# A change to a kernel

A Trainium2 kernel in raw Bass. Each change is traced through the code before it is run; then its result is given, and at the end why.

## The inputs

From the reference program:

~~~python
kernel_name = 'mk_audio_tower_d1_tok_audfeat512_r4_4b8731'
~~~

The reference program's inputs, by name, type and shape:

~~~text
x: float32 [32, 375, 128]
L0_tok_W: float32 [128, 128]
L0_tok_b: float32 [128]
L0_attn_Wu: float32 [384, 128]
L0_attn_bu: float32 [384]
L0_attn_Wv: float32 [384, 128]
L0_attn_bv: float32 [384]
L0_attn_Wo: float32 [128, 384]
L0_attn_bo: float32 [128]
L0_attn_Wp: float32 [128, 1]
L0_attn_bp: float32 [128]
L0_attn_Wl: float32 [3, 128, 128]
L0_attn_bl: float32 [3, 128]
L0_attn_Wr: float32 [384, 128]
L0_attn_br: float32 [384]
L0_ffn_Wg: float32 [128, 8]
L0_ffn_bg: float32 [8]
L0_ffn_W1: float32 [8, 128, 512]
L0_ffn_b1: float32 [8, 512]
L0_ffn_W2: float32 [8, 512, 128]
L0_ffn_b2: float32 [8, 128]
~~~

## The kernel

This version passes the check below. Parts that the changes do not touch are left out, as marked.

~~~python
from contextlib import ExitStack
import concourse.bass as bass
from concourse import mybir
F32 = mybir.dt.float32
F32R = mybir.dt.float32r
I32 = mybir.dt.int32
U32 = mybir.dt.uint32
ALU = mybir.AluOpType
ACT = mybir.ActivationFunctionType
P = 128
B, L, D = 32, 375, 128
K = 128
LO = L - K + 1
HALF = LO // 2
NB = 2
TOK = NB * LO
T = B // NB
PAIRS = T // 2
CH = 384
MC = CH // P
NE, FF = 8, 512
FC = FF // P
GROUPS = TOK // HALF
LN_EPS = 1e-5
SKEW = LO + HALF
LAGS = 512
Q = 64
QG = 4
GR = CH // QG
IT, GI = NE, GR // NE
M_TOK, M_L0, M_R, M_UVG, M_END = 0, 128, 512, 896, 1672
UVG = 2 * CH + NE
C_TOKB, C_WP, C_BP, C_BL, C_BR, C_BO, C_B2, C_END = 0, 1, 2, 3, 6, 9, 10, 18
def build(nc, x, feat, mats, wo, cols, rows, b1, w1, w2, out):
    h_dram = nc.dram_tensor("h_dram", [T, P, TOK], F32).ap()
    u_dram = nc.dram_tensor("u_dram", [T, P, MC, TOK], F32).ap()
    lag_dram = nc.dram_tensor("lag_dram", [CH, LAGS], F32).ap()
    o_dram = nc.dram_tensor("o_dram", [CH, B, LO], F32).ap()
    comb_dram = nc.dram_tensor("comb_dram", [2, NE * GROUPS, HALF], F32).ap()
    with ExitStack() as ctx:
        def sem(name):
            return ctx.enter_context(nc.semaphore(name))
        def in_sbuf(stack):
            return lambda name, shape, dt=F32: stack.enter_context(nc.sbuf_tensor(name, shape, dt))
        bank = [ctx.enter_context(nc.psum_tensor(f"bank{i}", [P, 512], F32)) for i in range(8)]
        sb = in_sbuf(ctx)
        wo_sb = sb("wo_sb", [P, MC, P])
        col_sb = sb("col_sb", [P, C_END])
        row_sb = sb("row_sb", [1, UVG])
# ... lines 50 to 63 left out
        r_ms = lb("r_ms", [P, LAGS])
        r_rms = lb("r_rms", [P, LAGS])
        w_layer = lb("w_layer", [P, P])
        b_layer = lb("b_layer", [P, 1])
        r_inv = lb("r_inv", [P, LAGS])
        r_g = lb("r_g", [P, LAGS])
        lag_sb = lb("lag_sb", [P, MC, LAGS])
        featT = lb("featT", [P, B])
        coef = lb("coef", [P, 3, B])
        pw = lb("pw", [P, 8, B])
        den = lb("den", [P, 7, B])
        tok_bias = lb("tok_bias", [P, 1])
        ee = [lb(f"ee{s}", [P, NB, LO - 1]) for s in range(2)]
        lag_stack.close()
        w1_hi = sb("w1_hi", [P, NE, FF], F32R)
        w1_lo = sb("w1_lo", [P, NE, FF], F32R)
        early = ExitStack()
        eb = in_sbuf(early)
        V = eb("V", [HALF, CH, 2, B])
        first = ExitStack()
        fb = in_sbuf(first)
        iota_i = fb("iota_i", [P, GROUPS, NE], I32)
        xt = [fb(f"xt{s}", [P, NB, L]) for s in range(2)]
        tn = [fb(f"tn{s}", [P, 3, NB]) for s in range(2)]
        sc = [fb(f"sc{s}", [P, NB, L]) for s in range(2)]
        ht = [fb(f"ht{s}", [P, TOK]) for s in range(2)]
        sq1 = [fb(f"sq1{s}", [P, TOK]) for s in range(2)]
        xc1 = [fb(f"xc1{s}", [P, TOK]) for s in range(2)]
        spread = [fb(f"spread{s}", [HALF, GROUPS, HALF]) for s in range(2)]
        rs_v, rs_y, rs_t = (fb(n, [HALF, 2 * GROUPS]) for n in ("rs_v", "rs_y", "rs_t"))
        rs_half = fb("rs_half", [HALF, 2 * GROUPS], I32)
        xn1 = [fb(f"xn1{s}", [P, TOK]) for s in range(2)]
        hl1 = [[fb(f"hl1{par}{s}", [P, 2, TOK], F32R) for s in range(2)] for par in range(2)]
        ut = [fb(f"ut{s}", [P, MC, TOK]) for s in range(2)]
        uvg_hi = fb("uvg_hi", [P, UVG], F32R)
        uvg_lo = fb("uvg_lo", [P, UVG], F32R)
        mat_sb = fb("mat_sb", [P, M_END])
        first.close()
        third = ExitStack()
        hb = in_sbuf(third)
        TR = 6
        skew = [hb(f"skew{r}", [P, QG, Q + Q + SKEW]) for r in range(TR)]
        ot = [hb(f"ot{q}", [P, 4, LO]) for q in range(3)]
        vst = [hb(f"vst{q}", [HALF, 16, 2, B]) for q in range(3)]
        w1_raw = hb("w1_raw", [P, FF])
        b1_raw = row_sb[:, 0:FF]
        third.close()
        early.close()
        w2_hi = sb("w2_hi", [P, NE, FF], F32R)
        w2_lo = sb("w2_lo", [P, NE, FF], F32R)
        w2_raw = [sb(f"w2_raw{k}", [P, FF]) for k in range(2)]
        uu0, hh0 = sb("uu0", [P, MC, TOK]), sb("hh0", [P, TOK])
        uu = [uu0, sb("uu1", [P, MC, TOK])]
        oo = [sb(f"oo{s}", [P, MC, TOK]) for s in range(2)]
        hh = [hh0, sb("hh1", [P, TOK])]
        h2 = [sb(f"h2{s}", [P, TOK]) for s in range(2)]
        centre_r = sb("centre_r", [P, P], F32R)
        mean_r = sb("mean_r", [P, P], F32R)
        h2_hi = sb("h2_hi", [P, TOK], F32R)
        h2_lo = sb("h2_lo", [P, TOK], F32R)
        sq2 = sb("sq2", [P, TOK])
        sq2_hi = sb("sq2_hi", [P, TOK], F32R)
        sq2_lo = sb("sq2_lo", [P, TOK], F32R)
        lnv2 = sb("lnv2", [P, TOK])
        y02 = sb("y02", [P, TOK])
        ys2 = sb("ys2", [P, TOK])
        nt2 = sb("nt2", [P, TOK])
        xn2 = sb("xn2", [P, TOK])
        hl3 = [sb(f"hl3{s}", [P, 2, TOK], F32R) for s in range(2)]
        lg = sb("lg", [HALF, GROUPS, NE])
        top = sb("top", [HALF, GROUPS, 8])
        topi = sb("topi", [HALF, GROUPS, 8], U32)
        topf = sb("topf", [HALF, GROUPS, 8])
        turn = sb("turn", [P, 1])
        gap = sb("gap", [HALF, GROUPS])
        ed = sb("ed", [HALF, GROUPS])
        es = sb("es", [HALF, GROUPS])
        pr = sb("pr", [HALF, 2, GROUPS])
        oh = sb("oh", [HALF, 2, GROUPS, NE])
        comb = sb("comb", [HALF, NE, GROUPS])
        cT = sb("cT", [NE * GROUPS, HALF])
        cb = [sb(f"cb{s}", [P, NE, TOK]) for s in range(2)]
        NR = 4
        hid_hi = [sb(f"hid_hi{r}", [P, TOK], F32R) for r in range(NR)]
        hid_lo = [sb(f"hid_lo{r}", [P, TOK], F32R) for r in range(NR)]
        scaled = [sb(f"scaled{r}", [P, TOK]) for r in range(2)]
        acc = [sb(f"acc{s}", [P, TOK]) for s in range(2)]
        wo_in = sem("wo_in")
# ... lines 152 to 158 left out
        lag_add, lag_inv, lag_g, lag_mm = sem("lag_add"), sem("lag_inv"), sem("lag_g"), sem("lag_mm")
        lag_out, lag_stored = sem("lag_out"), sem("lag_stored")
        x_in = [sem(f"x_in{s}") for s in range(2)]
        conv_steps, conv_done = sem("conv_steps"), sem("conv_done")
# ... lines 163 to 165 left out
        hi_done, lo_done = sem("hi_done"), sem("lo_done")
        stored1 = [sem(f"stored1{s}") for s in range(2)]
        uv_mm, uv_act = sem("uv_mm"), sem("uv_act")
        u_stored = [sem(f"u_stored{s}") for s in range(2)]
        skew_in = [sem(f"skew_in{r}") for r in range(TR)]
        v_staged = sem("v_staged")
# ... lines 172 to 190 left out
        H_CR, XN_CR, XC_CR, UV_CR, UM_CR, EV_CR, W_CR, DMA_CR = 4, 2, 2, 4, 14, 4, 1, 16
        RS = 12
        def m(a, n):
            return mat_sb[:, a:a + n]
        def col(c):
            return col_sb[:, c:c + 1]
        block = ctx.enter_context(nc.Block())
        @block.sync
        def _(sp):
            for s in range(2):
                sp.sem_inc(stored1[s], DMA_CR)
                sp.sem_inc(u_stored[s], DMA_CR)
            for q in range(3):
                sp.sem_inc(o_stored[q], DMA_CR)
            sp.dma_start(mat_sb[:], mats).then_inc(mats_in, 16)
            sp.dma_start(wo_sb[:], wo).then_inc(wo_in, 16)
# ... lines 207 to 211 left out
            def store_h(g):
                for s in range(2):
                    t = 2 * g + s
                    sp.wait_ge(h_done, H_CR + 2 * t + 2)
                    sp.dma_start(h_dram[bass.ds(t, 1)].rearrange("a p n -> (a p) n"), ht[s][:]).then_inc(stored1[s], 16)
            with sp.Fori(0, PAIRS - 1) as g:
                for s in range(2):
                    t = 2 * g + s
                    sp.wait_ge(conv_done, 2 * t + 2)
                    sp.dma_start(xt[s][:], x[:, bass.ds(NB * (t + 2), NB), :]).then_inc(x_in[s], 16)
                store_h(g)
            store_h(PAIRS - 1)
            sp.wait_ge(lag_out, MC)
            sp.dma_start(lag_dram.rearrange("(m p) n -> p m n", p=P), lag_sb[:]).then_inc(lag_stored, 16)
            sp.wait_ge(lag_stored, 16)
            def load_skew(g, r):
                if r % 4 == 0:
                    n, width, dst = Q, SKEW + Q, skew[r % TR][0:Q, :, Q:Q + SKEW + Q]
                else:
                    n, width = Q // 2, SKEW + Q + Q // 2
                    dst = skew[r % TR][Q:Q + n, :, 0:width]
                src = bass.AP(lag_dram.tensor, lag_dram.offset + QG * g * LAGS, [[1, n], [LAGS, QG], [1, width]])
                sp.dma_start(dst, src).then_inc(skew_in[r % TR], 16)
            def load_w1(e):
                sp.dma_start(w1_raw[:], w1[:, bass.ds(e, 1)].rearrange("p a n -> p (a n)")).then_inc(w1_in, 16)
                sp.dma_start(b1_raw, b1[bass.ds(e, 1), :]).then_inc(w1_in, 16)
            def load_w2(i):
                for k in range(2):
                    sp.dma_start(w2_raw[k][:], w2[:, bass.ds(2 * i - NE + k, 1)].rearrange("p a n -> p (a n)")
                                 ).then_inc(w2_in[k], 16)
            o_groups = o_dram.rearrange("(n q c) b l -> n (c b) q l", q=4, c=QG)
            sp.wait_ge(lo_done, T)
            for s in range(2):
                sp.wait_ge(stored1[s], DMA_CR + 16 * PAIRS)
            for r in range(TR):
                if r == 4:
                    for s in range(2):
                        sp.wait_ge(u_stored[s], DMA_CR + 16 * PAIRS)
                    sp.wait_ge(uv_mm, UM_CR + 7 * T)
                load_skew(r, r)
            load_w1(0)
            def toeplitz(i, more, second=False):
                for q in range(3):
                    if second and q == 1:
                        sp.wait_ge(v_staged, 12)
                        if not isinstance(i, int):
                            sp.wait_ge(w2_lo_done, 2 * i - NE + W_CR)
                        load_w2(i)
                    for r in range(4 * q, 4 * q + 4):
                        if more or r < GI - TR:
                            g = GI * i + r
                            sp.wait_ge(toep_mm, g + 1)
                            load_skew(g + TR, (r + TR) % GI)
                    sp.wait_ge(toep_out, EV_CR + GI * i + 4 * q + 4)
                    sp.dma_start(o_groups[bass.ds(3 * i + q, 1)].rearrange("a p q l -> (a p) q l"), ot[q][:]
                                 ).then_inc(o_stored[q], 16)
                if more:
                    sp.wait_ge(w1_mm, i + 1)
                    load_w1(i + 1)
            def load_uh(t, s):
                sp.dma_start(uu[s][:], u_dram[bass.ds(t, 1)].rearrange("a p m n -> (a p) m n")).then_inc(uoh_in[s], 16)
                sp.dma_start(hh[s][:], h_dram[bass.ds(t, 1)].rearrange("a p n -> (a p) n")).then_inc(uoh_in[s], 16)
            def load_o(t, s):
                for c in range(MC):
                    sp.dma_start(oo[s][:, c].rearrange("p (b l) -> p b l", b=NB),
                                 o_dram[P * c:P * c + P, bass.ds(NB * t, NB), :]).then_inc(uoh_in[s], 16)
# ... lines 278 to 284 left out
            for q in range(3):
                sp.wait_ge(o_stored[q], DMA_CR + 16 * IT)
            def load_uoh(t, s):
                load_uh(t, s)
                load_o(t, s)
            def spread_comb(t, s, i):
                if not (isinstance(t, int) and t < 2):
                    sp.wait_ge(scaled_done, NE * (t - 1))
                sp.wait_ge(cT_done, t + 1)
                sp.dma_start(comb_dram[s], cT[:]).then_inc(comb_stored[s], 16)
                sp.wait_ge(comb_stored[s], 16 * i + 16)
                flat = bass.AP(comb_dram.tensor, comb_dram.offset + s * NE * TOK, [[0, P], [1, NE * TOK]])
                sp.dma_start(cb[s][:].rearrange("p e n -> p (e n)"), flat).then_inc(cb_in[s], 16)
# ... lines 298 to 302 left out
            def tiles(i, prep_last, load):
                for s in range(2):
                    t = 2 * i + s
                    if load:
                        sp.wait_ge(att_done, t + 1)
                        sp.wait_ge(h2_done, t + 1)
                        load_uoh(t + 2, s)
                    if s == 0 or prep_last:
                        spread_comb(t + 1, 1 - s, i if s == 0 else i + 1)
                    sp.wait_ge(added, NE * t + NE)
                    sp.dma_start(out[:, bass.ds(t, 1), :].rearrange("p a n -> p (a n)"), acc[s][:]
                                 ).then_inc(out_stored[s], 16)
            tiles(0, True, True)
            with sp.Fori(1, PAIRS - 1) as i:
                tiles(i, True, True)
            tiles(PAIRS - 1, False, False)
            for s in range(2):
                sp.wait_ge(out_stored[s], 16 * PAIRS)
        @block.gpsimd
        def _(pool):
# ... lines 323 to 331 left out
            pool.affine_select(out=ident[:], in_=ident[:], compare_op=ALU.not_equal, fill=1.0,
                               base=0, pattern=[[-1, P]], channel_multiplier=1).then_inc(consts, 1)
            pool.iota(idx_i[:], pattern=[[-1, LAGS]], base=LO - 1, channel_multiplier=0).then_inc(iota_done, 1)
            pool.iota(iota_i[:], pattern=[[0, GROUPS], [1, NE]], base=0, channel_multiplier=0).then_inc(iota_done, 1)
            def scale_h(g):
                for s in range(2):
                    t = 2 * g + s
                    pool.wait_ge(conv_done, 2 * t + 2)
                    pool.wait_ge(stored1[s], 16 * g + DMA_CR)
                    pool.wait_ge(xc_done, t + 1)
                    pool.tensor_tensor(ht[s][:].rearrange("p (b l) -> p b l", b=NB), sc[s][:, :, K - 1:L],
                                       tn[s][:, 2].unsqueeze(2).to_broadcast([P, NB, LO]), ALU.mult
                                       ).then_inc(h_done, 2)
            def stage_layer(l):
                pool.wait_ge(lag_h, l + 1)
                pool.tensor_copy(w_layer[:], mat_sb[:, bass.ds(P * l + M_L0, P)]).then_inc(lag_staged, 1)
                pool.tensor_copy(b_layer[:], col_sb[:, bass.ds(l + C_BL, 1)]).then_inc(lag_staged, 1)
            def pair(g, par, ahead=True):
                pool.wait_ge(rs_steps, RS * g + RS)
                for s in range(2):
                    rstd = rs_y[:, GROUPS * s:GROUPS * s + GROUPS].unsqueeze(2).to_broadcast([HALF, GROUPS, HALF])
                    diag = ident[0:HALF, 0:HALF].unsqueeze(1).to_broadcast([HALF, GROUPS, HALF])
                    pool.tensor_tensor(spread[s][:], diag, rstd, ALU.mult).then_inc(spread_done, 1)
                if ahead:
                    scale_h(g + 1)
                for s in range(2):
                    t = 2 * g + s
                    pool.wait_ge(xn_done, XN_CR + t + 1)
                    if not isinstance(g, int) or g > 0:
                        pool.wait_ge(uv_mm, 14 * g)
                    pool.tensor_tensor(hl1[par][s][:, 0], xn1[s][:], one_col[:].to_broadcast([P, TOK]), ALU.add
                                       ).then_inc(hi_done, 1)
            pool.wait_ge(mats_in, 16)
            pool.wait_ge(cols_in, 32)
            scale_h(0)
            scale_h(1)
            pair(0, 0, False)
            with pool.Fori(0, 3) as j:
                stage_layer(j)
                pair(2 * j + 1, 1)
                pair(2 * j + 2, 0)
            pair(PAIRS - 1, 1, False)
            pool.wait_ge(uv_act, UV_CR + 7 * T)
            for s in range(2):
                pool.wait_ge(u_stored[s], DMA_CR + 16 * PAIRS)
                pool.wait_ge(stored1[s], DMA_CR + 16 * PAIRS)
            def stage_v(i, first):
                for q in range(3):
                    if not first:
                        pool.wait_ge(toep_mm, GI * i + 4 * q + 4 - GI)
                    pool.tensor_copy(vst[q][:], V[:, bass.ds(48 * i + 16 * q, 16)]).then_inc(v_staged, 1)
            stage_v(0, True)
            with pool.Fori(1, IT) as i:
                stage_v(i, False)
            def gated(t, s, i):
                pool.wait_ge(uoh_in[s], 80 * (i + 1))
                for c in range(MC):
                    pool.tensor_tensor(uu[s][:, c], uu[s][:, c], oo[s][:, c], ALU.mult).then_inc(y_done, 1)
            def low_h2(t, s):
                pool.wait_ge(h2_hi_done, t + 1)
                pool.tensor_tensor(h2_lo[:], h2[s][:], h2_hi[:].bitcast(F32), ALU.subtract).then_inc(h2_lo_done, 1)
            def low_sq(t):
                pool.wait_ge(sq2_done, t + 1)
                pool.tensor_tensor(sq2_lo[:], sq2[:], sq2_hi[:].bitcast(F32), ALU.subtract).then_inc(sq2_lo_done, 1)
            def experts(t, s, i, more, first, prep=True):
                for e in range(NE):
                    if prep and e == 0:
                        low_sq(t + 1)
                    if more and e == NE - 1:
                        low_h2(t + 2, s)
                    pool.wait_ge(scaled_done, NE * t + e + 1)
                    if e == 0:
                        if not first:
                            pool.wait_ge(out_stored[s], 16 * i)
                        src = h2[s]
                    else:
                        pool.wait_ge(added, NE * t + e)
                        src = acc[s]
                    pool.tensor_tensor(acc[s][:], src[:], scaled[e % 2][:], ALU.add).then_inc(added, 1)
                    if e == 4 and more:
                        gated(t + 2, s, i + 1)
            gated(0, 0, 0)
            low_h2(0, 0)
            low_sq(0)
            gated(1, 1, 0)
            low_h2(1, 1)
            for s in range(2):
                experts(s, s, 0, True, True)
            with pool.Fori(1, PAIRS - 1) as i:
                for s in range(2):
                    experts(2 * i + s, s, i, True, False)
            for s in range(2):
                experts(T - 2 + s, s, PAIRS - 1, False, False, s == 0)
        @block.tensor
        def _(pe):
            def split_product(ps, w_hi_, w_lo_, a_hi, a_lo, start, stop):
                pe.matmul(ps, w_hi_, a_hi, start=start, stop=False)
                pe.matmul(ps, w_hi_, a_lo, start=False, stop=False)
                return pe.matmul(ps, w_lo_, a_hi, start=False, stop=stop)
# ... lines 431 to 434 left out
            NET = RB[1]
# ... lines 436 to 440 left out
            HU = UVG // 2
            for k in range(2):
                pe.matmul(UV[k][:, 0:HU], centre[:], m(M_UVG + k * HU, HU), start=True, stop=False)
                pe.matmul(UV[k][:, 0:HU], row_mean[:], row_sb[:, k * HU:(k + 1) * HU],
                          start=False, stop=True).then_inc(fold_mm, 1)
            def net_ms(l):
                pe.wait_ge(lag_sq, l + 1)
                pe.matmul(NET[:, 0:LAGS], mean_mat[:], r_sq[:], start=True, stop=True).then_inc(lag_ms, 1)
            def net_layer(l, g):
                pe.wait_ge(lag_g, l + 1)
                pe.wait_ge(lag_staged, 2 * l + 2)
                pe.wait_ge(xn_done, XN_CR + 2 * g + 2)
                pe.matmul(NET[:, 0:LAGS], w_layer[:], r_g[:], start=True, stop=True).then_inc(lag_mm, 1)
            def net_last():
                pe.wait_ge(lag_g, 4)
                pe.wait_ge(xn_done, XN_CR + T)
                for c in range(MC):
                    pe.matmul(bank[c][:, 0:LAGS], m(M_R + P * c, P), r_g[:], start=True, stop=True).then_inc(lag_r, 1)
            def centred(g):
                for s in range(2):
                    t = 2 * g + s
                    pe.wait_ge(h_done, H_CR + 2 * t + 2)
                    pe.wait_ge(xc_copied, t + 1)
                    pe.matmul(XC1[s][:, 0:TOK], centre[:], ht[s][:], start=True, stop=True).then_inc(xc_done, 1)
            def variance(g):
                for s in range(2):
                    t = 2 * g + s
                    pe.wait_ge(sq_done, t + 1)
                    for q in range(GROUPS):
                        c = GROUPS * s + q
                        mm = pe.matmul(RB[0][0:HALF, c:c + 1], sq1[s][:, HALF * q:HALF * q + HALF], mean_mat[:, 0:1],
                                       start=True, stop=True)
                    mm.then_inc(var_done, 1)
            def spread_rstd(g, copied=None):
                for s in range(2):
                    t = 2 * g + s
                    pe.wait_ge(spread_done, t + 1)
                    if s == 1 and copied is not None:
                        pe.wait_ge(lag_copied, copied)
                    for q in range(GROUPS):
                        mm = pe.matmul(RB[s][:, HALF * q:HALF * q + HALF], mean_mat[0:HALF, :], spread[s][:, q],
                                       start=True, stop=True)
                    mm.then_inc(rb_done, 1)
            def project(g, par, ahead=True, net=None, last=False, copied=None):
                for k in range(14):
                    if ahead and k == 8:
                        centred(g + 2)
                    if ahead and k == 10:
                        variance(g + 2)
                    if not last and k == 3:
                        spread_rstd(g + 1, copied)
                    if net is not None and k == 7:
                        net_layer(net, g + 1)
                    if net is not None and k == 9:
                        net_ms(net + 1)
                    if last and k == 2:
                        net_last()
                    s, c = k // 7, k % 7
                    t = 2 * g + s
                    hi, lo = hl1[par][s][:, 0], hl1[par][s][:, 1]
                    if c == 0:
                        pe.wait_ge(hi_done, t + 1)
                        pe.wait_ge(lo_done, t + 1)
                    pe.wait_ge(uv_act, 7 * t + c + 1)
                    ps = UV[(14 * par + k) % 4]
                    if c < MC:
                        split_product(ps[:, 0:TOK], uvg_hi[:, P * c:P * c + P], uvg_lo[:, P * c:P * c + P],
                                      hi, lo, True, True).then_inc(uv_mm, 1)
                    else:
                        q = c - MC
                        th, tl = hi[:, HALF * q:HALF * q + HALF], lo[:, HALF * q:HALF * q + HALF]
                        pe.matmul(ps[0:HALF, 0:CH], th, uvg_hi[:, CH:2 * CH], start=True, stop=False)
                        pe.matmul(ps[0:HALF, 0:CH], th, uvg_lo[:, CH:2 * CH], start=False, stop=False)
                        pe.matmul(ps[0:HALF, 0:CH], tl, uvg_hi[:, CH:2 * CH], start=False, stop=True
                                  ).then_inc(uv_mm, 1)
            net_ms(0)
            centred(0)
            variance(0)
            centred(1)
            spread_rstd(0, 1)
            variance(1)
            pe.wait_ge(tau_done, 1)
            pe.wait_ge(fold_lo, 3)
            with pe.Fori(0, 3) as j:
                project(2 * j, 0, copied=j + 1)
                project(2 * j + 1, 1, net=j)
            project(PAIRS - 2, 0, ahead=False, copied=4)
            project(PAIRS - 1, 1, ahead=False, last=True)
            pe.wait_ge(uv_act, UV_CR + 7 * T)
            pe.wait_ge(lag_out, MC)
            def toeplitz(i):
                for r in range(GI):
                    if r == GI // 2:
                        pe.wait_ge(w1_in, 32 * i + 32)
                        pe.wait_ge(w1_lo_done, i + W_CR)
                        pe.matmul(bank[4][:], centre[:], w1_raw[:], start=True, stop=False)
                        pe.matmul(bank[4][:], row_mean[:], b1_raw, start=False, stop=True).then_inc(w1_mm, 1)
                    pe.wait_ge(skew_ready, GI * i + r + 1)
                    pe.wait_ge(toep_out, GI * i + r + 1)
                    if r % 4 == 0:
                        pe.wait_ge(v_staged, 3 * i + r // 4 + 1)
                    ps = bank[r % 4]
                    for k in range(2):
                        for c in range(QG):
                            mm = pe.matmul(ps[32 * c:32 * c + 32, 0:LO],
                                           vst[r // 4][:, QG * (r % 4) + c, k, :],
                                           skew[r % TR][0:HALF, c, Q + HALF * k:Q + HALF * k + LO],
                                           start=k == 0, stop=k == 1, skip_group_check=True)
                    mm.then_inc(toep_mm, 1)
            with pe.Fori(0, IT) as i:
                toeplitz(i)
            pe.wait_ge(toep_out, EV_CR + GR)
            pe.wait_ge(w1_lo_done, W_CR + NE)
            pe.wait_ge(wo_in, 16)
            UP, DOWN, ATT, XC = bank[0:4], bank[4:6], bank[6], bank[7]
            def prep_att(t, s):
                if not (isinstance(t, int) and t < 1):
                    pe.wait_ge(cT_done, t)
                for c in range(MC):
                    pe.wait_ge(y_done, MC * t + c + 1)
                    mm = pe.matmul(ATT[:, 0:TOK], wo_sb[:, c], uu[s][:, c], start=c == 0, stop=c == MC - 1)
                mm.then_inc(att_done, 1)
            def prep_xc(t, s):
                if not (isinstance(t, int) and t < 1):
                    pe.wait_ge(xn2_done, t)
                if isinstance(t, int) and t == 0:
                    pe.wait_ge(exact_done, 2)
                pe.wait_ge(h2_hi_done, t + 1)
                pe.matmul(XC[:, 0:TOK], centre_r[:], h2_hi[:], start=True, stop=False)
                pe.wait_ge(h2_lo_done, t + 1)
                pe.matmul(XC[:, 0:TOK], centre_r[:], h2_lo[:], start=False, stop=True).then_inc(xc2, 1)
            def prep_var(t):
                pe.wait_ge(sq2_hi_done, t + 1)
                pe.matmul(ATT[:, 0:TOK], mean_r[:], sq2_hi[:], start=True, stop=False)
                pe.wait_ge(sq2_lo_done, t + 1)
                pe.matmul(ATT[:, 0:TOK], mean_r[:], sq2_lo[:], start=False, stop=True).then_inc(var2, 1)
            def prep_gate(t, s):
                pe.wait_ge(hi2, t + 1)
                pe.wait_ge(lo2, t + 1)
                for q in range(GROUPS):
                    th = hl3[s][:, 0, HALF * q:HALF * q + HALF]
                    tl = hl3[s][:, 1, HALF * q:HALF * q + HALF]
                    ps = ATT[0:HALF, 2 * NE * q:2 * NE * q + 2 * NE]
                    pe.matmul(ps, th, gate_hl[:].rearrange("p k e -> p (k e)"), start=True, stop=False)
                    mm = pe.matmul(ps[:, 0:NE], tl, gate_hl[:, 0], start=False, stop=True)
                mm.then_inc(gate_mm, 1)
            def prep_turn(t):
                pe.wait_ge(comb_done, t + 1)
                pe.transpose(ATT[0:NE * GROUPS, 64:64 + HALF], comb[:].rearrange("p e g -> p (e g)"),
                             ident[0:HALF, 0:HALF]).then_inc(combT, 1)
            def down(t, k):
                e, f = k // FC, k % FC
                j = NE * FC * t + k
                pe.wait_ge(hid_l, j + 1)
                if f == 0 and not (isinstance(t, int) and t == 0 and e < 2):
                    pe.wait_ge(scaled_done, NE * t + e - 1)
                w = slice(P * f, P * f + P)
                mm = split_product(DOWN[e % 2][:, 0:TOK], w2_hi[:, e, w], w2_lo[:, e, w],
                                   hid_hi[k % NR][:], hid_lo[k % NR][:], f == 0, f == FC - 1)
                mm.then_inc(down_mm, 1)
            def up(t, k, s):
                e, f = k // FC, k % FC
                if not (isinstance(t, int) and t == 0 and k < 4):
                    pe.wait_ge(hid_l, NE * FC * t + k - 3)
                split_product(UP[k % 4][:, 0:TOK], w1_hi[:, e, P * f:P * f + P], w1_lo[:, e, P * f:P * f + P],
                              hl3[s][:, 0], hl3[s][:, 1], True, True).then_inc(up_mm, 1)
            LAG = 3
            def tile(t, s, prep=True, first=False):
                d = 2 if first else 0
                for k in range(NE * FC):
# ... lines 611 to 626 left out
                    if k >= LAG:
                        down(t, k - LAG)
                    elif not first:
                        down(t - 1, NE * FC + k - LAG)
            prep_att(0, 0)
# ... lines 632 to 637 left out
            tile(1, 1)
            with pe.Fori(1, PAIRS - 1) as i:
                for s in range(2):
                    tile(2 * i + s, s)
            tile(T - 2, 0)
            tile(T - 1, 1, prep=False)
            for k in range(NE * FC - LAG, NE * FC):
                down(T - 1, k)
        @block.scalar
        def _(act):
            act.sem_inc(uv_act, UV_CR)
            act.sem_inc(toep_out, EV_CR)
            act.wait_ge(cols_in, 32)
            act.wait_ge(z_done, 1)
            act.wait_ge(coef_steps, 1)
            UV, NET = bank[4:8], bank[3]
            act.activation(coef[:, 0], UV[2][:, 0:B], ACT.Sigmoid, bias=tok_bias[:], scale=0.1).then_inc(tau_done, 1)
            HU = UVG // 2
            act.wait_ge(iota_done, 3)
            act.activation(r_h[:], idx_f[:], ACT.Identity, bias=col(C_BP), scale=col(C_WP)).then_inc(lag_h, 1)
            act.wait_ge(lag_h, 1)
            act.activation(r_sq[:], r_h[:], ACT.Square).then_inc(lag_sq, 1)
            for k in range(2):
                act.wait_ge(fold_mm, k + 1)
                act.activation(uvg_hi[:, k * HU:(k + 1) * HU], UV[k][:, 0:HU], ACT.Copy).then_inc(fold_hi, 1)
            act.activation(gate_hl[:, 0], UV[1][:, HU - NE:HU], ACT.Copy).then_inc(fold_hi, 1)
            def square(g, s):
                t = 2 * g + s
                act.wait_ge(xc_done, XC_CR + t + 1)
                act.wait_ge(xn_done, t + 1)
                act.activation(sq1[s][:], bank[s][:, 0:TOK], ACT.Square).then_inc(sq_done, 1)
                act.activation(xc1[s][:], bank[s][:, 0:TOK], ACT.Copy).then_inc(xc_copied, 1)
            def rms(l):
                act.wait_ge(lag_copied, l + 1)
                act.activation(r_rms[:], r_ms[:], ACT.Sqrt).then_inc(lag_rms, 1)
            def project(g, par, ahead=True, net=None, last=False):
                for k in range(14):
                    if ahead and k in (9, 9):
                        [square(g + 2, n) for n in range(2) if (9, 9)[n] == k]
                    if net is not None and k == 7:
                        act.wait_ge(lag_mm, net + 1)
                        act.activation(r_h[:], NET[:, 0:LAGS], ACT.Identity, bias=b_layer[:]).then_inc(lag_h, 1)
                        act.wait_ge(lag_h, net + 2)
                        act.activation(r_sq[:], r_h[:], ACT.Square).then_inc(lag_sq, 1)
                    if last and k == 4:
                        for c in range(MC):
                            act.wait_ge(lag_r, c + 1)
                            act.activation(lag_sb[:, c], bank[c][:, 0:LAGS], ACT.Identity, bias=col(C_BR + c)
                                           ).then_inc(lag_out, 1)
                    s, c = k // 7, k % 7
                    t = 2 * g + s
                    ps = UV[(14 * par + k) % 4]
                    if c == 0:
                        act.wait_ge(u_stored[s], 16 * g + DMA_CR)
                    act.wait_ge(uv_mm, UM_CR + 7 * t + c + 1)
                    if c < MC:
                        act.activation(ut[s][:, c], ps[:, 0:TOK], ACT.Silu).then_inc(uv_act, 1)
                    else:
                        q = c - MC
                        act.activation(V[:, :, q % 2, bass.ds(NB * t + q // 2, 1)].rearrange("p c a -> p (c a)"),
                                       ps[0:HALF, 0:CH], ACT.Silu).then_inc(uv_act, 1)
                    if c == MC:
                        act.wait_ge(uv_act, UV_CR + 7 * t + MC)
                        act.dma_start(u_dram[bass.ds(t, 1)].rearrange("a p m n -> (a p) m n"), ut[s][:]
                                      ).then_inc(u_stored[s], 16)
            for s in range(2):
                square(0, s)
            rms(0)
            for s in range(2):
                square(1, s)
            with act.Fori(0, 3) as j:
                project(2 * j, 0)
                project(2 * j + 1, 1, net=j)
                rms(j + 1)
            project(PAIRS - 2, 0, ahead=False)
            project(PAIRS - 1, 1, ahead=False, last=True)
            def widen(i, r):
                b = skew[r % TR]
                act.wait_ge(skew_in[r % TR], 16 * (2 * i + r // TR) + 16)
                act.activation(b[Q + 32:P, :, 0:SKEW + Q], b[Q:Q + 32, :, 32:SKEW + Q + 32], ACT.Copy
                               ).then_inc(skew_wide, 1)
            def toeplitz(i, more, second=False):
                for r in range(GI):
                    if r % 4 == 0:
                        act.wait_ge(o_stored[r // 4], 16 * i + DMA_CR)
                    act.wait_ge(toep_mm, GI * i + r + 1)
                    act.activation(ot[r // 4][:, r % 4, ::-1], bank[r % 4][:, 0:LO], ACT.Copy).then_inc(toep_out, 1)
                    if r % 2 == 1:
                        if r + AHEAD < GI:
                            widen(i, r + AHEAD)
                        elif more:
                            widen(i + 1, r + AHEAD - GI)
                    if r == GI // 2:
                        act.wait_ge(w1_mm, i + 1)
                        act.activation(w1_hi[:, bass.ds(i, 1)].rearrange("p a n -> p (a n)"), bank[4][:], ACT.Copy
                                       ).then_inc(w1_hi_done, 1)
                    if second and r in (8, 10):
                        k = (r - 8) // 2
                        act.wait_ge(w2_in[k], 16 * (i - IT // 2) + 16)
                        act.activation(w2_hi[:, bass.ds(2 * i - NE + k, 1)].rearrange("p a n -> p (a n)"), w2_raw[k][:],
                                       ACT.Copy).then_inc(w2_hi_done, 1)
            for s in range(2):
                act.wait_ge(u_stored[s], DMA_CR + 16 * PAIRS)
            AHEAD = 4
            widen(0, 1)
            widen(0, 3)
            with act.Fori(0, IT // 2) as i:
                toeplitz(i, True)
            with act.Fori(IT // 2, IT - 1) as i:
                toeplitz(i, True, True)
            toeplitz(IT - 1, False, True)
            ATT, XC = bank[6], bank[7]
            def prep_h2_hi(t, s):
                act.wait_ge(h2_done, t + 1)
                act.activation(h2_hi[:], h2[s][:], ACT.Copy).then_inc(h2_hi_done, 1)
            def prep_sq(t):
                act.wait_ge(xc2, t + 1)
                act.activation(sq2_hi[:], XC[:, 0:TOK], ACT.Square).then_inc(sq2_hi_done, 1)
                if not (isinstance(t, int) and t < 1):
                    act.wait_ge(sq2_lo_done, t)
                act.activation(sq2[:], XC[:, 0:TOK], ACT.Square).then_inc(sq2_done, 1)
            def prep_rstd(t):
                act.wait_ge(var2, t + 1)
                act.activation(lnv2[:], ATT[:, 0:TOK], ACT.Ln, bias=eps_col[:]).then_inc(ln2, 1)
                act.wait_ge(ln2, t + 1)
                if not (isinstance(t, int) and t < 1):
                    act.wait_ge(xn2_done, t)
                act.activation(y02[:], lnv2[:], ACT.Exp, scale=-0.5).then_inc(y0s, 1)
                act.wait_ge(y0s, t + 1)
                act.activation(ys2[:], y02[:], ACT.Square).then_inc(yss, 1)
            def prep_hi(t, s):
                act.wait_ge(xn2_done, t + 1)
                if not (isinstance(t, int) and t < 2):
                    act.wait_ge(up_mm, NE * FC * (t - 1))
                act.activation(hl3[s][:, 0], xn2[:], ACT.Copy, bias=1.0).then_inc(hi2, 1)
            def prep_exp(t):
                act.wait_ge(gate_steps, 2 * t + 2)
                act.activation(ed[:], gap[:], ACT.Exp).then_inc(gap_exp, 1)
            def tile(t, s, prep, first=False):
                d = 2 if first else 0
                for k in range(NE * FC):
# ... lines 779 to 792 left out
                    act.wait_ge(up_mm, j + 1)
                    if not (isinstance(t, int) and t == 0 and k < NR):
                        act.wait_ge(down_mm, j - NR + 1)
                    act.activation(hid_hi[k % NR][:], bank[k % 4][:, 0:TOK], ACT.Relu).then_inc(hid_h, 1)
# ... lines 797 to 804 left out
            tile(1, 1, True)
            with act.Fori(1, PAIRS - 1) as i:
                for s in range(2):
                    tile(2 * i + s, s, True)
# ... lines 809 to 811 left out
        def _(dve):
# ... lines 813 to 822 left out
            def step(ins):
                nonlocal n
                n += 1
                ins.then_inc(coef_steps, 1)
                dve.wait_ge(coef_steps, n)
            dve.wait_ge(tau_done, 1)
            tau = coef[:, 0]
            step(dve.tensor_tensor(pw[:, 1], tau, tau, ALU.mult))
            step(dve.tensor_scalar(den[:, 0], tau, 1.0, None, ALU.add))
            for j in range(1, 7):
                step(dve.scalar_tensor_tensor(den[:, j], pw[:, j], 1.0, den[:, j - 1], ALU.add, ALU.mult))
                step(dve.tensor_tensor(pw[:, j + 1], pw[:, j], pw[:, j], ALU.mult))
            step(dve.tensor_scalar(coef[:, 1], pw[:, 7], -1.0, None, ALU.mult))
            step(dve.reciprocal(coef[:, 2], den[:, 6]))
            def net_copy(l):
                dve.wait_ge(lag_ms, l + 1)
                dve.tensor_copy(r_ms[:], bank[3][:, 0:LAGS]).then_inc(lag_copied, 1)
            def net_norm(l):
                dve.wait_ge(lag_rms, l + 1)
                dve.tensor_scalar(r_rms[:], r_rms[:], 1e-8, None, ALU.add).then_inc(lag_add, 1)
                dve.wait_ge(lag_add, l + 1)
                dve.reciprocal(r_inv[:], r_rms[:]).then_inc(lag_inv, 1)
                dve.wait_ge(lag_inv, l + 1)
                dve.scalar_tensor_tensor(r_g[:], r_h[:], 0.0, r_inv[:], ALU.max, ALU.mult).then_inc(lag_g, 1)
# ... lines 847 to 864 left out
            def rstd1(g):
                dve.wait_ge(var_done, 2 * g + 2)
                n = 0
                def step(ins):
                    nonlocal n
                    n += 1
                    ins.then_inc(rs_steps, 1)
                    dve.wait_ge(rs_steps, RS * g + n)
                step(dve.tensor_scalar(rs_v[:], bank[2][0:HALF, 0:2 * GROUPS], LN_EPS, None, ALU.add))
                step(dve.tensor_scalar(rs_half[:], rs_v[:].bitcast(I32), 1, None, ALU.arith_shift_right))
                step(dve.tensor_scalar(rs_y[:].bitcast(I32), rs_half[:], -1.0, float(0x5F3759DF), ALU.mult, ALU.add))
                for _ in range(3):
# ... lines 877 to 879 left out
                assert n == RS
            def norm1(g, par):
                for s in range(2):
                    t = 2 * g + s
# ... lines 884 to 888 left out
                for s in range(2):
                    t = 2 * g + s
                    dve.wait_ge(hi_done, t + 1)
                    dve.scalar_tensor_tensor(hl1[par][s][:, 1], xn1[s][:], 1.0, hl1[par][s][:, 0].bitcast(F32),
                                             ALU.add, ALU.subtract).then_inc(lo_done, 1)
            conv(0)
            HU = UVG // 2
# ... lines 896 to 905 left out
            with dve.Fori(0, 3) as j:
# ... lines 907 to 913 left out
                net_copy(j + 1)
            rstd1(PAIRS - 1)
            norm1(PAIRS - 1, 1)
            net_norm(3)
            def toeplitz(i, second=False):
                for r in range(GI):
                    b = skew[r % TR]
                    if r % 2 == 0:
                        dve.wait_ge(skew_in[r % TR], 16 * (2 * i + r // TR) + 16)
                    if r % 4 == 2:
                        dve.tensor_copy(b[Q + 32:P, :, 0:SKEW + Q], b[Q:Q + 32, :, 32:SKEW + Q + 32]
                                        ).then_inc(skew_wide2, 1)
                        dve.wait_ge(skew_wide2, GI // 4 * i + r // 4 + 1)
                    if r % 4 == 0:
                        ins = dve.tensor_copy(b[Q:P, :, Q:Q + SKEW], b[0:Q, :, 2 * Q:2 * Q + SKEW])
                    else:
                        if r % 2 == 1:
                            dve.wait_ge(skew_wide, GI // 2 * i + (r + 1) // 2)
                        ins = dve.tensor_copy(b[0:Q, :, Q:Q + SKEW], b[Q:P, :, 0:SKEW])
                    ins.then_inc(skew_ready, 1)
                    if r == GI // 2 + 2:
                        dve.wait_ge(w1_hi_done, i + 1)
                        w = bass.ds(i, 1)
                        dve.tensor_tensor(w1_lo[:, w].rearrange("p a n -> p (a n)"), bank[4][:],
                                          w1_hi[:, w].rearrange("p a n -> p (a n)").bitcast(F32), ALU.subtract
                                          ).then_inc(w1_lo_done, 1)
                if second:
                    for k in range(2):
                        e = 2 * i - NE + k
                        w = bass.ds(e, 1)
                        dve.wait_ge(w2_hi_done, e + 1)
                        dve.tensor_tensor(w2_lo[:, w].rearrange("p a n -> p (a n)"), w2_raw[k][:],
                                          w2_hi[:, w].rearrange("p a n -> p (a n)").bitcast(F32), ALU.subtract
                                          ).then_inc(w2_lo_done, 1)
# ... lines 948 to 951 left out
            ATT, XC = bank[6], bank[7]
            def prep_h2(t, s, i):
                dve.wait_ge(att_done, t + 1)
                dve.wait_ge(uoh_in[s], 80 * (i + 1))
                if not (isinstance(t, int) and t < 2):
                    dve.wait_ge(added, NE * (t - 2) + 1)
                dve.scalar_tensor_tensor(h2[s][:], ATT[:, 0:TOK], col(C_BO), hh[s][:], ALU.add, ALU.add
                                         ).then_inc(h2_done, 1)
            def prep_nt(t):
                dve.wait_ge(yss, t + 1)
                dve.scalar_tensor_tensor(nt2[:], ATT[:, 0:TOK], LN_EPS, ys2[:], ALU.add, ALU.mult).then_inc(nt2_done, 1)
            def prep_w(t):
                dve.wait_ge(nt2_done, t + 1)
                dve.scalar_tensor_tensor(nt2[:], nt2[:], -3.0, y02[:], ALU.add, ALU.mult).then_inc(w2s, 1)
            def prep_xn(t):
                dve.wait_ge(w2s, t + 1)
                if not (isinstance(t, int) and t < 1):
                    dve.wait_ge(lo2, t)
                dve.scalar_tensor_tensor(xn2[:], XC[:, 0:TOK], -0.5, nt2[:], ALU.mult, ALU.mult).then_inc(xn2_done, 1)
            def prep_lo(t, s):
                dve.wait_ge(hi2, t + 1)
                dve.scalar_tensor_tensor(hl3[s][:, 1], xn2[:], 1.0, hl3[s][:, 0].bitcast(F32), ALU.add, ALU.subtract
                                         ).then_inc(lo2, 1)
            G_A = 2
            route_steps, top_steps = sem("route_steps"), sem("top_steps")
            def prep_top(t):
                dve.wait_ge(gate_mm, t + 1)
                parts = ATT[0:HALF, 0:2 * NE * GROUPS].rearrange("p (g k e) -> p g k e", k=2, e=NE)
                dve.tensor_copy(lg[:], parts[:, :, 0]).then_inc(lg_high, 1)
                dve.wait_ge(lg_high, t + 1)
                dve.tensor_tensor(lg[:], parts[:, :, 1], lg[:], ALU.add).then_inc(gate_steps, 1)
                dve.wait_ge(gate_steps, G_A * t + 1)
                dve.memset(turn[:], 0.0)
                for g in range(GROUPS):
                    dve.max(top[:, g], lg[:, g]).then_inc(top_steps, 1)
            def prep_index(t):
                dve.wait_ge(top_steps, 8 * t + GROUPS)
                dve.memset(turn[:], 0.0)
                for g in range(GROUPS):
                    dve.max_index(topi[:, g], top[:, g], lg[:, g]).then_inc(top_steps, 1)
                dve.tensor_tensor(gap[:], top[:, :, 1], top[:, :, 0], ALU.subtract).then_inc(gate_steps, 1)
            def prep_comb(t):
                S = 8
                def bc(v):
                    return v.unsqueeze(2).to_broadcast([HALF, GROUPS, NE])
                dve.wait_ge(top_steps, 8 * t + 8)
                dve.tensor_copy(topf[:], topi[:]).then_inc(route_steps, 1)
                dve.wait_ge(gap_exp, t + 1)
                dve.tensor_scalar(es[:], ed[:], 1.0, None, ALU.add).then_inc(route_steps, 1)
                dve.wait_ge(route_steps, S * t + 2)
                dve.reciprocal(pr[:, 0], es[:]).then_inc(route_steps, 1)
# ... lines 1003 to 1009 left out
                dve.wait_ge(route_steps, S * t + 8)
                if not (isinstance(t, int) and t < 1):
                    dve.wait_ge(combT, t)
                dve.tensor_tensor(comb[:].rearrange("p e g -> p g e"), oh[:, 0], oh[:, 1], ALU.add).then_inc(comb_done, 1)
            def prep_turn(t):
                dve.wait_ge(combT, t + 1)
                dve.tensor_copy(cT[:], ATT[0:NE * GROUPS, 64:64 + HALF]).then_inc(cT_done, 1)
            def scale(t, e, s, i):
                dve.wait_ge(down_mm, NE * FC * t + FC * e + FC)
                dve.wait_ge(cb_in[s], 16 * i + 16)
                if not (isinstance(t, int) and t == 0 and e < 2):
                    dve.wait_ge(added, NE * t + e - 1)
                dve.scalar_tensor_tensor(scaled[e % 2][:], bank[4 + e % 2][:, 0:TOK], col(C_B2 + e), cb[s][:, e],
                                         ALU.add, ALU.mult).then_inc(scaled_done, 1)
            def tile(t, s, i, prep=True, first=False):
                d = 2 if first else 0
                for k in range(NE * FC):
# ... lines 1027 to 1054 left out
                    dve.wait_ge(hid_h, j + 1)
                    if not (isinstance(t, int) and t == 0 and k < NR):
                        dve.wait_ge(down_mm, j - NR + 1)
                    dve.scalar_tensor_tensor(hid_lo[k % NR][:], bank[k % 4][:, 0:TOK], 0.0,
                                             hid_hi[k % NR][:].bitcast(F32), ALU.max, ALU.subtract
                                             ).then_inc(hid_l, 1)
                    if k % FC == 3:
                        if k > 4:
                            scale(t, k // FC - 1, s, i)
                        elif not first:
                            scale(t - 1, NE - 1, 1 - s, i if s == 1 else i - 1)
            prep_h2(0, 0, 0)
# ... lines 1067 to 1071 left out
            tile(1, 1, 0)
            with dve.Fori(1, PAIRS - 1) as i:
                for s in range(2):
                    tile(2 * i + s, s, i)
            tile(T - 2, 0, PAIRS - 1)
            tile(T - 1, 1, PAIRS - 1, prep=False)
            scale(T - 1, NE - 1, 1, PAIRS - 1)
def kernel(**inputs):
    import numpy as np
# ... lines 1081 to 1083 left out
    def lay(v):
        return np.ascontiguousarray(v)
    def by_part(v):
        return v.reshape(-1, P).T
    arrays = {
        "x_t": lay(a["x"].transpose(2, 0, 1)),
        "feat": lay(a["x"][:, -1, :].T),
        "mats": lay(np.concatenate(
            [a["L0_tok_W"].T, *(w.T for w in a["L0_attn_Wl"]), a["L0_attn_Wr"].T, a["L0_attn_Wu"].T,
             a["L0_attn_Wv"].T, a["L0_ffn_Wg"]], axis=1)),
        "wo": lay(a["L0_attn_Wo"].T.reshape(MC, P, P).transpose(1, 0, 2)),
        "cols": lay(np.concatenate(
            [by_part(a[n]) for n in ("L0_tok_b", "L0_attn_Wp", "L0_attn_bp", "L0_attn_bl", "L0_attn_br",
                                     "L0_attn_bo", "L0_ffn_b2")], axis=1)),
        "rows": lay(np.concatenate([a["L0_attn_bu"], a["L0_attn_bv"], a["L0_ffn_bg"]])[None]),
        "b1": lay(a["L0_ffn_b1"]),
        "w1": lay(a["L0_ffn_W1"].transpose(1, 0, 2)),
# ... lines 1101 to 1103 left out
    aps = [nc.dram_tensor(n, v.shape, mybir.dt.from_np(v.dtype), kind="ExternalInput").ap() for n, v in arrays.items()]
    out = nc.dram_tensor("out_t", [P, T, TOK], F32, kind="ExternalOutput").ap()
# ... lines 1106 to 1109 left out
~~~

## The check

Each version is built for the chip and then run in the instruction-level simulator with its race detector on. The run must end, and the outputs must be finite and agree with the reference within bounds. A version can fail by a data race, a semaphore race, a deadlock, NaN or inf, wrong values, a read of memory that it has not written, or a refusal by the build. The simulator fills memory that was never written with NaN and refuses most reads of bytes that still belong to an earlier tile.

## Change 1, to the kernel above

~~~diff
--- before.py
+++ after.py
@@ -372,9 +372,7 @@
                 pair(2 * j + 2, 0)
             pair(PAIRS - 1, 1, False)
             pool.wait_ge(uv_act, UV_CR + 7 * T)
-            for s in range(2):
-                pool.wait_ge(u_stored[s], DMA_CR + 16 * PAIRS)
-                pool.wait_ge(stored1[s], DMA_CR + 16 * PAIRS)
+            pool.wait_ge(lag_out, MC)
             def stage_v(i, first):
                 for q in range(3):
                     if not first:
@@ -481,19 +479,19 @@
                         mm = pe.matmul(RB[s][:, HALF * q:HALF * q + HALF], mean_mat[0:HALF, :], spread[s][:, q],
                                        start=True, stop=True)
                     mm.then_inc(rb_done, 1)
-            def project(g, par, ahead=True, net=None, last=False, copied=None):
+            def project(g, par, ahead=True, net=None, last=False, copied=None, spread_next=True):
                 for k in range(14):
                     if ahead and k == 8:
                         centred(g + 2)
                     if ahead and k == 10:
                         variance(g + 2)
-                    if not last and k == 3:
+                    if spread_next and k == 3:
                         spread_rstd(g + 1, copied)
                     if net is not None and k == 7:
                         net_layer(net, g + 1)
                     if net is not None and k == 9:
                         net_ms(net + 1)
-                    if last and k == 2:
+                    if last and k == 10:
                         net_last()
                     s, c = k // 7, k % 7
                     t = 2 * g + s
@@ -524,8 +522,8 @@
             with pe.Fori(0, 3) as j:
                 project(2 * j, 0, copied=j + 1)
                 project(2 * j + 1, 1, net=j)
-            project(PAIRS - 2, 0, ahead=False, copied=4)
-            project(PAIRS - 1, 1, ahead=False, last=True)
+            project(PAIRS - 2, 0, ahead=False, copied=4, last=True)
+            project(PAIRS - 1, 1, ahead=False, spread_next=False)
             pe.wait_ge(uv_act, UV_CR + 7 * T)
             pe.wait_ge(lag_out, MC)
             def toeplitz(i):
@@ -679,7 +677,7 @@
                         act.activation(r_h[:], NET[:, 0:LAGS], ACT.Identity, bias=b_layer[:]).then_inc(lag_h, 1)
                         act.wait_ge(lag_h, net + 2)
                         act.activation(r_sq[:], r_h[:], ACT.Square).then_inc(lag_sq, 1)
-                    if last and k == 4:
+                    if last and k == 12:
                         for c in range(MC):
                             act.wait_ge(lag_r, c + 1)
                             act.activation(lag_sb[:, c], bank[c][:, 0:LAGS], ACT.Identity, bias=col(C_BR + c)
@@ -709,8 +707,8 @@
                 project(2 * j, 0)
                 project(2 * j + 1, 1, net=j)
                 rms(j + 1)
-            project(PAIRS - 2, 0, ahead=False)
-            project(PAIRS - 1, 1, ahead=False, last=True)
+            project(PAIRS - 2, 0, ahead=False, last=True)
+            project(PAIRS - 1, 1, ahead=False)
             def widen(i, r):
                 b = skew[r % TR]
                 act.wait_ge(skew_in[r % TR], 16 * (2 * i + r // TR) + 16)
~~~

### Trace

1. The diff, in order.
 - Pool, before `stage_v`: the waits on `u_stored[0..1]` and `stored1[0..1]` go and `pool.wait_ge(lag_out, MC)` comes in. Behind them are the writes of `vst`.
 - PE `project`: new argument `spread_next=True`; `spread_rstd` now hangs on it (banks 2 and 3 by use), and `net_last` moves from k=2 to k=10 (banks 0..2, `lag_r`).
 - PE calls: `last=True` goes from pair 7 to pair 6; pair 7 gets `spread_next=False`.
 - ACT `project`: evacuation into `lag_sb` (`lag_out`) moves from k=4 to k=12, and `last=True` again goes from pair 7 to pair 6.

2. Constants: LO=248, HALF=124, TOK=496, GROUPS=4, T=16, PAIRS=8, MC=3, CH=384, UVG=776. `uv_act` ends at 4+112=116.

3. Which projects call `spread_rstd`? Pairs 0..5 by default, so for pairs 1..6; pair 6 by default, for pair 7 with `copied=4`; pair 7 passes False. The set is the earlier one. Without `spread_next` on pair 6, its `last=True` would have dropped the pair 7 spread, but the new condition no longer depends on `last`. Closed.

4. Can PE stall for ever at k=10 of pair 6? `net_last` waits for `lag_g` 4 and `xn_done` XN_CR+16.
 - `variance(7)` was issued in project 5 at k=10, `net_ms(3)` at k=9 there, and `spread_rstd(7, 4)` at k=3 of project 6, all ahead of the new place.
 - Pool's high part for pair 7 waits `uv_mm` 14*7=98. The final waits, such as `UM_CR + 7 * T`, count a credit of 14, so 84 real increments are needed: pairs 0..5. PE has issued those.
 - DVE runs `rstd1(7)`, `norm1(7)`, `net_norm(3)`; the last needs `rms(3)`, which ACT issues after project 5. The inner lines of `norm1` and `rstd1` are partly left out; the printed waits of this chain need nothing from PE after k=9 of pair 6.
 No cycle here.

5. Can ACT and PE block each other? At k=12 ACT waits for `lag_r` 1..3, raised by PE before its k=10 product. PE k=10 needs `uv_act` 7*13+3+1=95, which with credit 4 is 91 real increments, through ACT's k=6. PE k=13 needs ACT k=9, and pair 7's k=0 and k=1 need ACT k=10 and k=11. ACT has passed all of these before it reaches its k=12 block. PE's next product needing ACT k=12 is pair 7's k=2, by which time `net_last` has long been issued. No deadlock.

6. Are banks 0..2 free at the new place? `xn_done` XN_CR+16 means that `norm1(7)` has finished its reads of banks 2 and 3, after the spread of pair 7 in banks 2 and 3, which came after `rstd1(7)` read bank 2. Pair 6 has `ahead=False`, and so has pair 7, so no `centred` or `variance` writes banks 0..2 later. The projections use banks 4..7. The first `toeplitz` write is behind PE's `lag_out` 3. How `norm1` orders the ACT copy of banks 0 and 1 lies in left-out lines; `net_last` still waits on that same final `xn_done` count. No fault is shown.

7. Does the earlier `lag_out` let SP overwrite live bytes? SP stores `lag_sb`, then waits `lo_done` 16 and both `stored1` before `load_skew(0..3)`. `third` starts where `first` started, since `first.close()` precedes it and V stays. Each skew is 4*500*4=8000 bytes, so four cover offsets 0..32000. The `first` buffers before `hl1` add up without padding: 128 + 6000 + 48 + 6000 + 11904 (`ht`, `sq1`, `xc1`) + 3968 (`spread`) + 128 + 3968 (`xn1`) = 32144. The four skews end before `hl1`, and `lo_done` 16 follows the last use of `xn1` and `spread`. Skews 4 and 5, and `load_w1`, are still behind `u_stored` and `uv_mm`. Closed.

8. What do the Pool writes of `vst` land on, now that their gate is changed? Continue the layout of `first`:
 - `hl1`: 8 planes of 1984 = 15872, so 32144..48016.
 - `ut`: 2*5952 = 11904, so 48016..59920; `ut[1]` is 53968..59920.
 - `uvg_hi`, `uvg_lo`: 6208, to 66128. `mat_sb`: 6688, to 72816.
 Layout of `third`: six skews end at 48000, three `ot` of 3968 end at 59904, and `vst` takes 59904..72192.
 So `vst[0]` begins 16 bytes before `ut[1]` ends. Rounding each tensor up to 32 bytes turns xt and sc into 3008 and tn into 32, so `ut` ends at 59968 while `vst` still begins at 59904: the overlap grows to 64 bytes. Rounding to 64 bytes moves `ut`'s end to 60160 and leaves `vst` in place. Padding does not separate them.

9. Do the waits cover each overlapped buffer?
 - `uvg_hi`/`uvg_lo`: PE's last read precedes the last `uv_mm`, which precedes the last `uv_act`; 116 closes it.
 - `mat_sb`: `net_last` reads `m(M_R...)`, and `lag_out` 3 closes it.
 - `ut[1]` as written by ACT: closed by 116.
 - `ut[1]` as read by the store: `act.dma_start(u_dram[...], ut[s][:]).then_inc(u_stored[s], 16)`. For t=15 it is issued at c=3; ACT then runs c=4, 5, 6, and the last raises `uv_act` to 116. That shows the DMA was issued, not that it read its source. On DMA the Trainium skill says that the completion semaphore's full increment is what shows the data has landed, and engines run on independently.

10. Does any other path bring the completion of that store to Pool before `pool.tensor_copy(vst[q][:], ...)`? `lag_out` is raised in pair 6, before the t=15 store is even issued. ACT's waits on `u_stored` after project 7 and SP's at r==4 reach Pool only through later `toep_mm`, and `stage_v(0, True)` skips that wait. The removed line `pool.wait_ge(u_stored[s], DMA_CR + 16 * PAIRS)` was the only one. So the first copy, into `vst[0]`, writes partitions 0..123 of the last columns of `ut[1][:, 2]` while the store of tile 15 may still be reading them.

11. Is the removed `stored1` wait harmful too? `ht` lies at about 12176..16144, under skews 1 and 2, not under `vst`. SP still waits `stored1` before loading those. Harmless.

12. Weighing: the moved network matmuls, the bank reuse, the counts and SP's loads hold together. The lost `u_stored` wait leaves the Pool write of `vst[0]` unordered with the DMA read of `ut[1]`'s tail, 16 bytes or more per partition. This missing order exists on every schedule, whatever the timing; if the write won, u for tile 15 would also be damaged. The forecast is a data race in SBUF reported at the first `stage_v` copy.

Verdict before the run: it fails with a data race (chance of passing: 5 in 100).

### Result

The version read memory that it had not written, or went out of bounds.

~~~text
RuntimeError: Attempt to read data for sbuf tensor ut1 (id: 64) accessed memory that's potentially conflicting with
  - vst0 (line 44, 
~~~

## Trying a fix

Steps 8 to 10 found this fault. The refused read of `ut1` is the store of tile 15 on ACT's queue; the conflicting `vst0` is `vst[0]`, first written by Pool in `stage_v(0, True)` without `u_stored[1]`. The message is cut after "line 44". Only that store's completion can gate the copy.

~~~diff
--- before.py
+++ after.py
@@ -374,4 +374,5 @@
             pool.wait_ge(uv_act, UV_CR + 7 * T)
             pool.wait_ge(lag_out, MC)
+            pool.wait_ge(u_stored[1], DMA_CR + 16 * PAIRS)
             def stage_v(i, first):
                 for q in range(3):
~~~

`u_stored[1]` ends at 16 + 16 * 8 = 144, which the wait names, so all eight stores from `ut[1]` have finished before `vst[0]` is written. `ut[0]` and `ht` lie below `vst[0]` and need no wait here. ACT issues the store without needing `v_staged`, so no cycle arises. What remains is a fault in the moved `net_last` that the first one hid, through left-out lines of `norm1`; the printed counts speak against it. Chance of passing: 91 in 100.

The patched version passed the check.

The pass confirms that waiting for 144 on `u_stored[1]` removes the refusal, and that no fault behind it shows in `net_last` or the moved evacuation; on a chip it was not run. The patch cures the fault with one of the four removed waits; the other three stay out. The printed lines show no second place to mend.

## Why change 1 failed

The deciding rule is on the Trainium skill's DMA page: only the full completion increment shows that a DMA has finished. `uv_act` at 116 shows that the store was issued, and `lag_out` is raised earlier still. Before the change, Pool's `u_stored` wait protected the tail of `ut[1]`. Without it a chip could store V values as u (not run).

The trace in hindsight. Steps 8 to 10 reached the cause. The error is in step 12, which forecast "a data race in SBUF reported at the first `stage_v` copy", and in the verdict line, which repeats that forecast. It assumed that a missing order must surface as the race detector's report, at the write. It did not ask what the simulator does if the write comes first. The check as printed also refuses a read of bytes that still belong to an earlier tile, and the message shows the same kind of refusal for bytes that a later tensor has taken. The report therefore falls on the DMA's read. The byte sums of step 8 hold on recount.

To carry over. When a change drops a DMA-completion wait ahead of writes into reused SBUF, add up both layouts to the byte, find which bytes of the DMA's source or destination the wait protected, and check whether another wait still carries that completion. If the new owner can write before the DMA reads, weigh a refused stale read beside a data race.
